# A change to a kernel

A Trainium2 kernel in raw Bass. Each change is traced through the code before it is run; then its result is given, and at the end why.

## The inputs

From the reference program:

~~~python
kernel_name = 'mk_gnn_resnorm_d2_gnn_r64_12c019'
_drawn_inputs = setup_inputs
def setup_inputs(seed: int=0):
    np.random.seed(seed)
    _w = jnp.asarray
    def _rec_inputs():
        import jax
        import jax.numpy as jnp
        _gk = jax.random.key(seed)
        x = 7.22e-05 + 1 * jax.random.normal(jax.random.fold_in(_gk, 1), (100000, 64), jnp.float32)
        src = jax.random.randint(jax.random.fold_in(_gk, 2), (50000,), 0, 100000, jnp.int32)
        dst = jnp.minimum((100000 * jax.random.uniform(jax.random.fold_in(_gk, 3), (50000,)) ** 2.0).astype(jnp.int32), 99999)
        _o = jnp.argsort(dst, stable=True)
        src = src[_o]
        dst = dst[_o]
        return (x, src, dst)
    x, src, dst = _rec_inputs()
    def _L0_gnn_setup():
        import jax, jax.numpy as jnp
        import numpy as np
        N = 2048
        IN_DIM = 64
        OUT_DIM = 64
        K = 6
        E = N * K
        key = jax.random.key(seed)
        k1, k2, k3, k4 = jax.random.split(key, 4)
        x = jax.random.normal(k1, (N, IN_DIM), dtype=jnp.float32)
        W = jax.random.normal(k2, (2 * IN_DIM, OUT_DIM), dtype=jnp.float32) / np.sqrt(2 * IN_DIM)
        b = jax.random.normal(k3, (OUT_DIM,), dtype=jnp.float32) * 0.01
        tgt = jnp.repeat(jnp.arange(N, dtype=jnp.int32), K)
        src = jax.random.randint(k4, (E,), 0, N, dtype=jnp.int32)
        edge_index = jnp.stack([tgt, src], axis=0)
        return {'x': x, 'W': W, 'b': b, 'edge_index': edge_index}
    _L0_gnn_all = _L0_gnn_setup()
    _L0_gnn_in = {k: v for k, v in _L0_gnn_all.items() if k in ('W', 'b')}
    del _L0_gnn_all
    def _L1_gnn_setup():
        import jax, jax.numpy as jnp
        import numpy as np
        N_NODES = 100000
        N_EDGES = 25000
        N_CHANNELS = 64
        HIDDEN_DIM = 32
        POLY_DEGREE = 5
        DEG_CLAMP = 1000000.0
        key = jax.random.key(seed)
        k1, k2, k3, k4, k5, k6 = jax.random.split(key, 6)
        x = jax.random.normal(k1, (N_NODES, N_CHANNELS), dtype=jnp.float32)
        edge_index = jax.random.randint(k2, (2, N_EDGES), 0, N_NODES, dtype=jnp.int32)
        fan1 = N_CHANNELS + 4
        W1 = jax.random.uniform(k3, (HIDDEN_DIM, fan1), jnp.float32, -1.0, 1.0) / np.sqrt(fan1)
        b1 = jax.random.uniform(k4, (HIDDEN_DIM,), jnp.float32, -1.0, 1.0) / np.sqrt(fan1)
        W2 = jax.random.uniform(k5, (POLY_DEGREE + 1, HIDDEN_DIM), jnp.float32, -1.0, 1.0) / np.sqrt(HIDDEN_DIM)
        b2 = jax.random.uniform(k6, (POLY_DEGREE + 1,), jnp.float32, -1.0, 1.0) / np.sqrt(HIDDEN_DIM)
        return {'x': x, 'edge_index': edge_index, 'W1': W1, 'b1': b1, 'W2': W2, 'b2': b2}
    _L1_gnn_all = _L1_gnn_setup()
    _L1_gnn_in = {k: v for k, v in _L1_gnn_all.items() if k in ('W1', 'b1', 'W2', 'b2')}
    del _L1_gnn_all
    return {'x': x, 'src': src, 'dst': dst, 'L0_gnn_W': _L0_gnn_in['W'], 'L0_gnn_b': _L0_gnn_in['b'], 'L1_gnn_W1': _L1_gnn_in['W1'], 'L1_gnn_b1': _L1_gnn_in['b1'], 'L1_gnn_W2': _L1_gnn_in['W2'], 'L1_gnn_b2': _L1_gnn_in['b2']}
def setup_inputs(seed=0):
    import zlib
    import numpy as np
    out = dict(_drawn_inputs(seed))
    spreads = {}
    factors = {'L0_gnn_b': 8.0}
    for name, (base, spread) in spreads.items():
        noise = np.random.default_rng([zlib.crc32(name.encode()), seed]).standard_normal(out[name].shape)
        drawn = base * np.exp(spread * noise) if base else spread * noise
        out[name] = jnp.asarray(drawn.astype(out[name].dtype))
    for name, factor in factors.items():
        out[name] = (out[name] * factor).astype(out[name].dtype)
    return out
~~~

## The kernel

This version passes the check below. Parts that the changes do not touch are left out, as marked.

~~~python
from contextlib import ExitStack, contextmanager
import concourse.bass as bass
from concourse import mybir
FP32, FP16, BF16 = mybir.dt.float32, mybir.dt.float16, mybir.dt.bfloat16
I32, U32, U8 = mybir.dt.int32, mybir.dt.uint32, mybir.dt.uint8
ALU = mybir.AluOpType
ACT = mybir.ActivationFunctionType
AX = mybir.AxisListType
ds = bass.ds
P = 128
N = 100000
C = 64
# ... lines 13 to 18 left out
FAR = float(1 << 20)
# ... lines 20 to 22 left out
NROW = 2 * NP
# ... lines 24 to 27 left out
GT = 4
GPOS = GT * P
NG = 100
NT = NG * GT
# ... lines 32 to 43 left out
NST = 2 * GT + KN
ROUNDS = 49
# ... lines 46 to 51 stand in the diff
def bc(ap, n):
    return ap.unsqueeze(2).to_broadcast([ap.shape[0], ap.shape[1], n])
# ... lines 54 to 56 left out
    def sem(name):
        held.append(nc.alloc_semaphore(name))
        return held[-1]
# ... lines 60 to 66 left out
        self.eng, self.sem, self.n = eng, sem, 0
# ... lines 68 to 71 left out
def settle(eng, k, *values):
    for v in values:
        eng.lower_val(v)
    eng.wait_ge(k.begun, 1)
    return values
# ... lines 77 to 79 left out
def build(nc, x, src, dst, W0, b0, W1, b1, W2, b2, out):
# ... lines 81 to 90 left out
    d.factor = dram("factor", [N, 1], FP32)
    d.tab = [dram("tab0", [NPOS + P, 2 * C], FP32), dram("tab1", [NPOS + P, 3 * C], FP32)]
    d.own = dram("own", [NPOS + P, 2 * C], FP32)
    with ExitStack() as keep:
        def sb(name, shape, dt=FP32):
            return keep.enter_context(nc.sbuf_tensor(name, shape, dt))
# ... lines 97 to 100 left out
        k.last, k.idle = (t[0:NP, :] for t in k.spare)
        k.coef, k.eps, k.rounds = sb("coef", [P, 8]), sb("eps", [P, 1]), sb("rounds", [1, 8], I32)
        k.Wd, k.Wb = sb("Wd", [P, C]), sb("Wb", [EXT, 2 * C])
        k.begun, k.late_away = nc.alloc_semaphore("begun"), nc.alloc_semaphore("late_away")
        count_and_place(nc, d, k)
        with nc.sbuf_tensor("cont", [C, NPOS + 16], U8) as cont, ExitStack() as scope:
            def sb(name, shape, dt=FP32):
                return scope.enter_context(nc.sbuf_tensor(name, shape, dt))
            k.cont = cont
            k.to, k.nd = sb("to", [P, NT], U32), sb("nd_rec", [P, NT, 4])
            k.Ds = sb("Ds", [P, NT])
# ... lines 112 to 130 left out
def count_and_place(nc, d, k):
    with ExitStack() as scope:
        def sb(name, shape, dt=FP32):
            return scope.enter_context(nc.sbuf_tensor(name, shape, dt))
        sem = scope.enter_context(semaphores(nc))
# ... lines 136 to 150 left out
        def sb(name, shape, dt=FP32):
            return front.enter_context(nc.sbuf_tensor(name, shape, dt))
# ... lines 153 to 163 left out
        vch, pch = sem("vch"), sem("pch")
        weights_in, blank_Wb = sem("weights_in"), sem("blank_Wb")
        with (nc.sbuf_tensor("ids", [P, 2, BLK, P], I32) as ids,
# ... lines 167 to 171 left out
            def _(pool):
                pool.sem_inc(k.begun, 1)
# ... lines 174 to 197 left out
            def _(act):
                act.dma_start(wa[C:, :], d.W0[0:C, :]).then_inc(weights_in, 16)
                act.dma_start(wb[C:, :], d.W0[C:2 * C, :]).then_inc(weights_in, 16)
                act.wait_ge(blank_Wb, 1)
                act.dma_start(k.Wb[0:C, 0:C], d.W0[C:2 * C, :]).then_inc(weights_in, 16)
                act.dma_start(k.Wb[C + 1:C + 2, 0:C], d.b0.unsqueeze(0)).then_inc(weights_in, 16)
                act.wait_ge(const_ready, 1)
                act.dma_start(k.Wb[C:C + 1, C:2 * C], k.ones[0:1, 0:C]).then_inc(weights_in, 16)
                act.wait_ge(weights_in, 5 * 16)
            @block.vector
            def _(dve):
# ... lines 209 to 211 left out
                dve.memset(rec0[:, :, C:EXT], float(N)).then_inc(init, 1)
# ... lines 213 to 240 left out
            def _(pe):
                pe.wait_ge(const_ready, 1)
                pe.wait_ge(rows_ready, 1)
                for which in range(2):
                    for b in range(BLK):
                        last = pe.transpose(tr_ps[:, which, b * P:(b + 1) * P], rows[:, which, b, :], k.ident[:])
                    last.then_inc(tr_done, 1)
# ... lines 248 to 267 left out
        oh_ready, oh_used, far_done, dst_ready = (
            [sem(f"{nm}{s}") for s in range(2)] for nm in ("oh_ready", "oh_used", "far_done", "dst_ready"))
# ... lines 270 to 272 left out
        pairs = lambda *names: [[sem(f"{nm}{s}") for s in range(2)] for nm in names]
        x_gathered = [sem(f"x_gathered{s}") for s in range(4)]
        with ExitStack() as inner:
            isb = lambda name, shape, dt=FP32: inner.enter_context(nc.sbuf_tensor(name, shape, dt))
# ... lines 277 to 279 left out
            far = isb("far", [P, 2, 4, NROW])
# ... lines 281 to 284 left out
            def _(dve):
                dve.memset(zero[:], 0.0).then_inc(zero_ready, 1)
                with dve.Fori(0, EB // 2) as i:
                    for u in range(2):
                        dve.wait_ge(oh_used[u], i)
                        for j in range(4):
                            t = ds(i * 2 + u + j * EB, 1)
                            dve.tensor_scalar(ohp[:, u, j], k.iota[:, 0:NROW], hi[:, 0, t], None, ALU.is_equal)
                            for w in range(2):
                                last = dve.tensor_scalar(ohc[:, u, j, w], k.iota[:], lo[:, w, t], None, ALU.is_equal)
                            last.then_inc(oh_ready[u], 1)
                link = Chain(dve, cch)
                dve.wait_ge(counted, 1)
                for w in range(3):
                    link(dve.tensor_copy(cnt[:, w].rearrange("p (h c) -> p h c", h=2), cps[w][:, :, 0:NR]))
            @block.gpsimd
            def _(pool):
                for t in range(GATHERS):
                    if t >= 4:
                        pool.wait_ge(x_gathered[t % 4], t // 4 * 16)
                    pool.indirect_dma_start(
                        out=edge_x[:, t // 4, t % 4, 0:C], out_offset=None, in_=d.x,
                        in_offset=bass.IndirectOffsetOnAxis(ap=x_at[:, t:t + 1], axis=0),
                    ).then_inc(x_gathered[t % 4], 16)
                for s in range(4):
                    pool.wait_ge(x_gathered[s], GATHERS // 4 * 16)
            @block.scalar
            def _(act):
                def dst_rows(i, u):
# ... lines 314 to 320 left out
                    act.activation(ohd[:, u], far[:, u], ACT.Relu, bias=1.0, scale=-1.0).then_inc(dst_ready[u], 1)
                act.wait_ge(init, 3)
                act.dma_start(d.x_ext[N:N + 1, :], x_pad[:]).then_inc(fills, 16)
# ... lines 324 to 330 left out
            def _(sp):
                parts = d.rec.rearrange("(p a r) f -> p a (r f)", p=P, r=REC_W)
                sp.wait_ge(init, 3)
                with sp.Fori(0, REC // P // REC_W) as c:
                    done, = settle(sp, k, c)
                    sp.wait_ge(dst_ready[0], done)
                    sp.dma_start(parts[:, ds(c, 1), :], rec0[:].rearrange("p r f -> p (r f)").unsqueeze(1)
                                 ).then_inc(rec_filled, 16)
# ... lines 339 to 361 left out
        with ExitStack() as inner:
            isb = lambda name, shape, dt=FP32: inner.enter_context(nc.sbuf_tensor(name, shape, dt))
# ... lines 364 to 379 left out
            def _(dve):
                link = Chain(dve, fch)
                def hot_bytes(i, s):
                    dve.wait_ge(picked_flag[s], i)
                    dve.tensor_tensor(ohq[:, s], k.iota[:, 0:QB].unsqueeze(1).to_broadcast([P, 4, QB]),
                                      bc(lo8[:, ds(i * 8 + s * 4, 4)], QB), ALU.is_equal).then_inc(hotq[s], 1)
# ... lines 386 to 434 left out
            def _(pool):
                for t in range(GATHERS, ET):
                    if t >= 4:
                        pool.wait_ge(x_gathered[t % 4], t // 4 * 16)
                    pool.indirect_dma_start(
                        out=edge_x[:, t // 4, t % 4, 0:C], out_offset=None, in_=d.x,
                        in_offset=bass.IndirectOffsetOnAxis(ap=x_at[:, t:t + 1], axis=0),
                    ).then_inc(x_gathered[t % 4], 16)
                for s in range(4):
                    pool.wait_ge(x_gathered[s], ET // 4 * 16)
            @block.scalar
            def _(act):
                def rows(i, s):
                    act.wait_ge(hi_in[s], i * 16 + 16)
                    act.wait_ge(hiT_ready[1 - s], i + s)
                    for h in range(2):
                        act.activation(dist[:, h], hibc[0:NP, s], ACT.Abs, bias=part[0:NP, h:h + 1]
                                       ).then_inc(dist_done[s], 1)
                    act.wait_ge(dist_done[s], i * 2 + 2)
                    act.wait_ge(looked[s], i)
                    act.activation(hiT[:, s], dist[:], ACT.Relu, bias=1.0, scale=-1.0).then_inc(hiT_ready[s], 1)
                with act.Fori(0, EB // 2) as i:
                    for s in range(2):
                        rows(i, s)
            @block.sync
            def _(sp):
                def load(i, s):
                    twice, = settle(sp, k, i * 2)
                    sp.wait_ge(dist_done[s], twice)
                    sp.dma_start(hibc[:, s], d.dst_hi_rows[ds(i * (2 * GPOS) + s * GPOS, GPOS)].partition_broadcast(P)
                                 ).then_inc(hi_in[s], 16)
                sp.wait_ge(init, 3)
                with sp.Fori(0, EB // 2) as i:
                    for s in range(2):
                        load(i, s)
                sp.wait_ge(rec_filled, REC // P // REC_W * 16)
                sp.wait_ge(fills, n_fills)
# ... lines 472 to 503 left out
        with ExitStack() as inner:
            isb = lambda name, shape, dt=FP32: inner.enter_context(nc.sbuf_tensor(name, shape, dt))
# ... lines 506 to 549 left out
            def _(act):
                act.wait_ge(pref_in, 1)
                act.activation(k.D[:], k.D[:], ACT.Sqrt).then_inc(pref_out, 1)
            @block.tensor
            def _(pe):
                pe.wait_ge(pref_in, 2)
                pe.matmul(offps[:, 0:4], k.upper[0:NP, 0:NP], tot[:], start=True, stop=True)
                pe.matmul(offps[:, 4:8], k.ones[0:NP, 0:NP], tot[:], start=True, stop=True).then_inc(pref_out, 1)
# ... lines 558 to 568 left out
        with ExitStack() as inner:
            isb = lambda name, shape, dt=FP32: inner.enter_context(nc.sbuf_tensor(name, shape, dt))
# ... lines 571 to 588 left out
            def _(sp):
# ... lines 590 to 609 left out
                sp.dma_start(d.factor.rearrange("(p c) f -> p (c f)", c=NC), k.D[:]).then_inc(factor_stored, 16)
# ... lines 611 to 636 left out
            def _(dve):
# ... lines 638 to 669 left out
                def turn(i, s, first=False):
# ... lines 671 to 728 left out
            def _(act):
# ... lines 730 to 738 left out
                def factor(i, s):
                    act.wait_ge(wide_in[s], i * 32 + 32)
                    act.wait_ge(nd_ready, 1)
                    act.activation(wide[:, s, :, D_COL:], nd_all[:, ds(i * (2 * KN) + s * KN, KN), :], ACT.Copy
                                   ).then_inc(wide_ready[s], 1)
# ... lines 744 to 805 left out
def staggered(eng, more, ns, *steps, ready=None, early=None, then=None):
    most = max(lag for lag, _ in steps)
    assert most <= ns
    for s in range(ns):
        for lag, step in steps:
# ... lines 811 to 816 left out
    with eng.Fori(0, more) as i:
        if ready:
            ready(i, i + 1)
        for s in range(ns):
            for lag, step in steps:
                step(i + 1, s - lag) if s >= lag else step(i, s - lag + ns)
    if ready:
        ready(more)
    for s in range(most):
        for lag, step in steps:
            if s < lag:
# ... lines 828 to 833 stand in the diff
        for lag, last, step in steps:
            g = t - lag
            if i is not None:
                step(i + g // ns, g % ns)
            elif 0 <= g <= last:
                step(g // ns, g % ns)
    for t in range(head * ns):
        period(t)
# ... lines 842 to 852 stand in the diff
            return scope.enter_context(nc.sbuf_tensor(f"{nm}_M", shape, dt))
        def ps(nm, shape, n=2):
            return [scope.enter_context(nc.psum_tensor(f"{nm}{s}_M", shape, FP32)) for s in range(n)]
        sem = scope.enter_context(semaphores(nc))
        def slots(*names):
            return [[sem(f"{nm}{s}_M") for s in range(NS)] for nm in names]
        ids = sb("ids", [P, NS, GT, 2])
        behind = sb("behind", [P, NS, GT, 1])
        at = sb("at", [P, NS, GT], U32)
        rows = sb("rows", [P, NS, GT, EXTW])
# ... lines 863 to 866 left out
        far_a, far_b = sb("far_a", [P, NS, GT]), sb("far_b", [P, NS, GT])
        ends = sb("ends", [P, NS, GT])
# ... lines 869 to 874 left out
        u = sb("u", [P, NS, GT, C])
        given = sb("given", [P, NS, GT, 3 * C])
# ... lines 877 to 883 stand in the diff
        marked, zT_done, xT_ready, vT_done, cont_ready = slots("marked", "zT_done", "xT_ready", "vT_done", "cont_ready")
        pen_ready, max_done, sum_done = slots("pen_ready", "max_done", "sum_done")
        far_ab, far_ready, pT_done, pairT_ready = slots("far_ab", "far_ready", "pT_done", "pairT_ready")
        back_done, u_done, small, M2_done, std_done, shift_done = slots(
            "back_done", "u_done", "small", "M2_done", "std_done", "shift_done")
        idle_ready, chunk_summed, far_back, row_ready, row_summed, row_away = slots(
# ... lines 890 to 896 stand in the diff
        M2c, total_c = k.M2[0:NP, 0:NG, 2 * GT:], k.total[0:NP, 0:NG, 2 * GT:]
        M2u = k.M2[:, 3:3 + LAST + 1, GT:2 * GT]
        def chunks(kept):
            return kept[:].rearrange("p (g n) -> p g n", n=KN)
        def all_squares(eng):
            for s in range(NS):
                eng.wait_ge(M2_done[s], NG // NS + (1 if s == 0 else 0))
# ... lines 904 to 923 left out
        def _(sp):
            by_column = d.x.rearrange("(p c) f -> p c f", c=NC)
            def load_ids(i, s):
                if not isinstance(i, int) or i:
                    before, = settle(sp, k, i * NS + (s - NS + 1))
                    sp.wait_ge(told, before)
# ... lines 930 to 936 left out
            def load_x(i, s):
# ... lines 938 to 941 left out
            def load_chunk(i, s):
                before, = settle(sp, k, i)
                sp.wait_ge(chunk_summed[s], before)
                node_dma(sp, chunk_in[s], lambda a, b: chunk[a:b, s], lambda a, b: by_column[a:b, columns(i, s), :])
            def give(i, s):
                again, = settle(sp, k, i + 1)
                sp.wait_ge(far_back[s], again)
                sp.wait_ge(row_ready[s], again)
# ... lines 950 to 956 stand in the diff
        def _(pool):
            def gather(g):
# ... lines 959 to 963 left out
                for j in range(GT):
                    pool.indirect_dma_start(
                        out=rows[:, s, j, :], out_offset=None, in_=d.x_ext,
                        in_offset=bass.IndirectOffsetOnAxis(ap=at[:, s, j:j + 1], axis=0),
                    ).then_inc(gathered[s], 16)
            def factor(t):
                pool.wait_ge(told, t // GT + 1)
                pool.indirect_dma_start(
                    out=k.Ds[:, t:t + 1], out_offset=None, in_=d.factor,
# ... lines 973 to 1006 stand in the diff
                pe.wait_ge(xT_ready[s], i + 1)
                two_before(pe, i, s, max_done)
                two_before(pe, i, s, cont_ready)
                pe.matmul(vT[s % 2][:], k.Wb[:], xT[:, s % 2], start=True, stop=True).then_inc(vT_done[s], 1)
            def best_back(i, s):
                settle(pe, k)
# ... lines 1013 to 1024 left out
            def turn(i, s):
# ... lines 1026 to 1044 left out
            def sum_chunk(i, s):
                settle(pe, k)
# ... lines 1047 to 1049 left out
            def sum_rows(i, s):
                settle(pe, k)
                pe.wait_ge(row_ready[s], i + 1)
                pe.matmul(k.sums_ps[0:GT, 0:GT * C], ends[:, s], row[:, s],
                          start=False, stop=True, skip_group_check=True).then_inc(row_summed[s], 1)
# ... lines 1055 to 1061 stand in the diff
            def turned(i, s):
                act.wait_ge(zT_done[s], i + 1)
                two_before(act, i, s, vT_done)
                act.activation(xT[0:C + 1, s % 2], zT[:], ACT.Copy).then_inc(xT_ready[s], 1)
            def follow(i, s):
                act.wait_ge(vT_done[s], i + 1)
                act.activation(k.cont[:, positions(i, s, 1)], vT[s % 2][C:2 * C, :], ACT.Copy).then_inc(cont_ready[s], 1)
            def penalty(i, s):
# ... lines 1070 to 1073 left out
            def far(i, s):
# ... lines 1075 to 1095 left out
            def make_rows(i, s):
# ... lines 1097 to 1100 left out
                for j in range(GT):
                    last = act.activation(row[:, s, j], u[:, s, j], ACT.Identity, scale=rstd[:, b, GT + j:GT + j + 1],
# ... lines 1103 to 1109 stand in the diff
        @block.vector
# ... lines 1111 to 1116 stand in the diff
            dve.memset(st[:], 0.0)
            dve.memset(given[:, :, :, 0:C], 0.0)
            dve.memset(xT[C:EXT, :, :], 1.0).then_inc(begun, 1)
            dve.memset(zero[:], 0.0).then_inc(zeroed, 1)
            dve.wait_ge(begun, 1)
            def target(i, s):
                dve.wait_ge(ids_in[s], i * 32 + 32)
                dve.wait_ge(gathered[s], i * (GT * 16))
                dve.tensor_copy(at[:, s], ids[:, s, :, 0]).then_inc(ids_ready[s], 1)
            def mark(i, s):
                dve.wait_ge(gathered[s], i * (GT * 16) + GT * 16)
                dve.tensor_tensor(rows[:, s, :, C], ids[:, s, :, 1], behind[:, s, :, 0], ALU.is_equal).then_inc(marked[s], 1)
            def far_factors(i, s):
# ... lines 1130 to 1134 left out
            def far_moments(i, s):
# ... lines 1136 to 1139 left out
                dve.scalar_tensor_tensor(k.to[:, tiles(i, s)], rows[:, s, :, C], FAR, ids[:, s, :, 1], ALU.mult, ALU.add
                                         ).then_inc(told, 1)
            def first_layer(i, s):
# ... lines 1143 to 1146 left out
            def chunk_moments(i, s):
# ... lines 1148 to 1152 left out
            def row_moments(i, s):
# ... lines 1154 to 1177 left out
            def inverse(i, s):
# ... lines 1179 to 1188 left out
            def shifts(i, s):
# ... lines 1190 to 1192 left out
                if behind_all(i, s):
                    return
# ... lines 1195 to 1206 stand in the diff
            link(dve.reciprocal(ru[:], tu[:]))
            link(dve.tensor_tensor(by_group(ru), by_group(ru), M2u, ALU.mult))
            link(dve.scalar_tensor_tensor(tu[:], k.to[:, 0:ROUNDS * 4 * HT], FAR, ru[:], ALU.is_lt, ALU.mult,
# ... lines 1210 to 1218 left out
def mixing(nc, d, k):
    F = C + 4
    with ExitStack() as own:
        def sb(nm, shape):
            return own.enter_context(nc.sbuf_tensor(nm, shape, FP32))
        blocks, part, csum, feat = sb("c_blocks", [KN, BANK]), sb("c_part", [1, BANK]), sb("c_sum", [1, C]), sb("c_feat", [1, F])
        tiny = sb("c_tiny", [1, 10])
# ... lines 1226 to 1237 stand in the diff
            sp.dma_start(b1[:], d.b1.unsqueeze(1)).then_inc(w_in, 16)
            sp.dma_start(b2[:], d.b2.unsqueeze(0)).then_inc(w_in, 16)
            with nc.allow_non_contiguous_dma(reason="192 weights, turned"):
                sp.dma_start(w2[:], d.W2.rearrange("k h -> h k")).then_inc(w_in, 16)
        @block.vector
        def _(dve):
            link = Chain(dve, vch)
            dve.tensor_tensor(blocks[:].rearrange("p (a c) -> p a c", c=C), k.sums_ps[:].rearrange("p (a c) -> p a c", c=C),
                              bc(k.ident[0:KN, 0:KN], C), ALU.mult).then_inc(to_pe, 1)
            dve.wait_ge(of_pe, 1)
            link(dve.tensor_copy(part[:], wide[:]))
            link(dve.tensor_reduce(csum[:], part[:].rearrange("p (a c) -> p c a", c=C), AX.X, ALU.add))
            dve.wait_ge(of_pe, 2)
# ... lines 1251 to 1257 left out
            dve.tensor_scalar(tiny[:, 3:4], tiny[:, 2:3], 1.0 / (total - 1), None, ALU.mult).then_inc(to_act, 1)
            dve.memset(feat[:, C + 2:C + 3], float(N))
            link(dve.memset(feat[:, C + 3:C + 4], float(E)))
            dve.wait_ge(of_act, 1)
            dve.sem_inc(to_pe, 1)
            dve.wait_ge(of_pe, 3)
            dve.wait_ge(w_in, 64)
            link(dve.scalar_tensor_tensor(prod[:], w1[:], 1.0, cps[0:HID, 0:F], ALU.mult, ALU.mult,
                                          accum_out=h[:, 0:1]))
            dve.tensor_scalar(h[:, 1:2], h[:, 0:1], b1[:], 0.0, ALU.add, ALU.max).then_inc(to_pe, 1)
            dve.wait_ge(of_pe, 4)
            link(dve.tensor_tensor(lg[:, 0:NCOEF], cps[0:1, 0:NCOEF], b2[:], ALU.add))
            link(dve.tensor_reduce(tiny[:, 4:5], lg[:, 0:NCOEF], AX.X, ALU.max))
            dve.tensor_scalar(lg[:, 0:NCOEF], lg[:, 0:NCOEF], tiny[:, 4:5], None, ALU.subtract).then_inc(to_act, 1)
            dve.wait_ge(of_act, 2)
# ... lines 1273 to 1277 left out
            dve.scalar_tensor_tensor(cf[:, 7:8], cf[:, 6:7], EPS, cf[:, 6:7], ALU.mult, ALU.mult).then_inc(to_pe, 1)
            dve.wait_ge(of_pe, 5)
            link(dve.tensor_copy(k.coef[:], cps[:, 0:8]))
        @block.scalar
        def _(act):
            act.wait_ge(to_act, 1)
            act.activation(feat[:, C + 1:C + 2], tiny[:, 3:4], ACT.Sqrt).then_inc(of_act, 1)
            act.wait_ge(to_act, 2)
            act.activation(cf[:, 0:NCOEF], lg[:, 0:NCOEF], ACT.Exp).then_inc(of_act, 1)
        @block.tensor
        def _(pe):
            pe.wait_ge(to_pe, 1)
            pe.matmul(wide[:], k.ones[0:KN, 0:1], blocks[:], start=True, stop=True).then_inc(of_pe, 1)
            pe.matmul(cps[0:1, 0:2], k.ones[:, 0:1], k.qs[:], start=True, stop=True).then_inc(of_pe, 1)
            pe.wait_ge(to_pe, 2)
            pe.matmul(cps[0:HID, 0:F], k.ones[0:1, 0:HID], feat[:], start=True, stop=True).then_inc(of_pe, 1)
            pe.wait_ge(to_pe, 3)
            pe.wait_ge(w_in, 64)
            pe.matmul(cps[0:1, 0:NCOEF], h[:, 1:2], w2[:], start=True, stop=True).then_inc(of_pe, 1)
            pe.wait_ge(to_pe, 4)
            pe.matmul(cps[:, 0:8], k.ones[0:1, 0:P], cf[:], start=True, stop=True).then_inc(of_pe, 1)
HT = 2
HPOS = HT * P
def rounds_here(eng, k):
    first = eng.value_load(k.rounds[0:1, 0:1], min_val=2, max_val=ROUNDS)
    gap = eng.value_load(k.rounds[0:1, 5:6], min_val=0, max_val=ROUNDS - 2)
    return first, gap
def near_round(i, first, gap, top=ROUNDS - 1):
# ... lines 1306 to 1314 left out
def sum_pass(nc, d, k, name, coef, gather, chunks, store=None, late=None):
    NS = 4
    first, final = coef == 5, coef == 1
    width = gather.shape[1]
    with ExitStack() as scope:
        def sb(nm, shape, dt=FP32):
            return scope.enter_context(nc.sbuf_tensor(f"{nm}_{name}", shape, dt))
        def ps(nm, shape):
            return [scope.enter_context(nc.psum_tensor(f"{nm}{s}_{name}", shape, FP32)) for s in range(NS)]
        sem = scope.enter_context(semaphores(nc))
        def slots(*names):
            return [[sem(f"{nm}{s}_{name}") for s in range(NS)] for nm in names]
# ... lines 1327 to 1337 left out
        if late:
# ... lines 1339 to 1343 left out
            l_D, l_total, l_delta, l_both, l_M2, l_std, l_rstd, l_shift = (
                sb(f"l_{nm}", [P, NS * HT]) for nm in ("D", "total", "delta", "both", "M2", "std", "rstd", "shift"))
            l_in, l_chain, l_M2_done, l_std_done, l_shift_done, l_res_ready = (
                sem(f"l_{nm}_{name}") for nm in ("in", "chain", "M2_done", "std_done", "shift_done", "res_ready"))
# ... lines 1348 to 1350 left out
        node_in, node_made, node_away = slots("node_in", "node_made", "node_away")
        near_ready, weighed_ready = slots("near_ready", "weighed_ready")
# ... lines 1353 to 1358 stand in the diff
        block = scope.enter_context(nc.Block())
        def rounds(eng):
            column = 2 if final else 0
            return eng.value_load(k.rounds[0:1, column:column + 1], min_val=2, max_val=ROUNDS)
        def placed(eng):
            if not final:
                return lambda i, top=None: i
            first, gap = rounds_here(eng, k)
            return lambda i, top=ROUNDS - 1: near_round(i, first, gap, top)
# ... lines 1368 to 1375 left out
        def _(pool):
            n = rounds(pool)
            with pool.Fori(0, n) as i:
                for s in range(NS):
                    again, before = settle(pool, k, i + 1, i)
                    pool.wait_ge(at_ready[s], again)
                    pool.wait_ge(z_ready[s], before)
                    for j in range(HT):
                        pool.indirect_dma_start(
# ... lines 1385 to 1390 stand in the diff
            c0, c1 = chunks
            def columns(i, s):
                return ds(i * (NS * KD) + (s + c0) * KD, KD)
# ... lines 1394 to 1404 left out
            if late:
                act.activation(l_to[:], k.to[:, here], ACT.Copy)
                act.wait_ge(l_M2_done, 1)
                act.activation(l_std[:], l_M2[:], ACT.Sqrt, bias=k.coef[:, 7:8], scale=1.0 / C).then_inc(l_std_done, 1)
# ... lines 1409 to 1411 left out
                                          bias=l_shift[:, j:j + 1])
                last.then_inc(l_res_ready, 1)
            turns_of_four = (c1 - c0) // NS
            if first:
                act.activation(k.dev[:], k.M2n[:], ACT.Sqrt, bias=k.coef[0:NP, 7:8], scale=1.0 / C).then_inc(dev_done, 1)
                act.wait_ge(made, 4)
            staggered(act, turns_of_four - 1, NS, (0, load), (2, result))
            for s in range(NS):
                act.wait_ge(node_away[s], turns_of_four * 32)
        @block.vector
        def _(dve):
            more, place = rounds_more(dve), placed(dve)
            if final:
                dve.tensor_scalar(Dk[:], k.nd[:, 0:ROUNDS * NS * HT, 0], k.coef[:, 1:2], None, ALU.mult)
            dve.memset(sums[:, NS - 1, HPOS - 1:HPOS], 0.0).then_inc(blank, 1)
            dve.wait_ge(blank, 1)
            def fetch(i, s):
                dve.wait_ge(gathered[s], i * (HT * 16))
                dve.tensor_copy(at[:, s], k.nd[:, position_tiles(place(i, ROUNDS), s), 1]).then_inc(at_ready[s], 1)
# ... lines 1431 to 1471 left out
            def give_back(i, s):
                dve.wait_ge(backT_done[s], i + 1)
                dve.wait_ge(away[s], i * leaves)
                of, to = backT[s][:, 0:HT * C], back[:, s].rearrange("p j c -> p (j c)")
                if first:
                    dve.wait_ge(own_in[s], i * 16 + 16)
                    dve.tensor_tensor(to, of, own[:, s].rearrange("p j c -> p (j c)"), ALU.add).then_inc(back_ready[s], 1)
                else:
                    dve.tensor_copy(to, of).then_inc(back_ready[s], 1)
            def dense_factors():
                link = Chain(dve, made)
                dve.wait_ge(dev_done, 1)
# ... lines 1484 to 1491 stand in the diff
                link(dve.tensor_scalar(l_D[:], k.Ds[:, here], k.coef[:, 1:2], None, ALU.mult))
                for j in range(NS * HT):
# ... lines 1494 to 1503 left out
            def late_shifts():
                dve.wait_ge(l_std_done, 1)
# ... lines 1506 to 1512 stand in the diff
                          (2, add_near), ready=places_ready(dve, place), **extra)
            elif first:
                staggered(dve, more, NS, (0, fetch_next), (2, weigh), (4, give_back), (3, running_sum), early=dense_factors)
            else:
                staggered(dve, more, NS, (0, fetch_next), (2, mix), (4, give_back), (2, weigh), (3, running_sum), **extra)
        @block.tensor
        def _(pe):
            def turn(i, s):
                again, before = settle(pe, k, i + 1, i)
                pe.wait_ge(z_ready[s], again)
                pe.wait_ge(scanned[s], before)
                for j in range(HT):
                    last = pe.transpose(zT[s][:, j * P:(j + 1) * P], z[:, s, j, :], k.ident[:])
                last.then_inc(zT_done[s], 1)
            def turn_back(i, s):
                again, before = settle(pe, k, i + 1, i)
                pe.wait_ge(scanned[s], again)
                pe.wait_ge(back_ready[s], before)
                for j in range(HT):
                    last = pe.transpose(backT[s][:, j * C:(j + 1) * C], sums[:, s, j * P:(j + 1) * P],
                                        k.ident[0:C, 0:C])
                last.then_inc(backT_done[s], 1)
            staggered(pe, rounds_more(pe), NS, (0, turn), (1, turn_back))
        @block.sync
        def _(sp):
# ... lines 1538 to 1541 left out
            def give(i, s):
# ... lines 1543 to 1557 left out
            if stores:
                landed, = settle(sp, k, n * leaves)
                for s in range(NS):
                    sp.wait_ge(away[s], landed)
def results(nc, d, k):
    NS = 4
    with ExitStack() as scope:
        def sb(nm, shape, dt=FP32):
            return scope.enter_context(nc.sbuf_tensor(f"{nm}_L", shape, dt))
        sem = scope.enter_context(semaphores(nc))
        def slots(*names):
            return [[sem(f"{nm}{s}_L") for s in range(NS)] for nm in names]
        to = sb("to", [P, NS, HT], U32)
# ... lines 1571 to 1582 left out
        block = scope.enter_context(nc.Block())
        def rounds(eng):
# ... lines 1585 to 1590 left out
        def _(sp):
            def load(i, at, s):
                before, = settle(sp, k, i)
                sp.wait_ge(y_done[s], before)
                sp.dma_start(both_own[:, s], position_rows(d.own, at, s)).then_inc(own_in[s], 16)
            n, (first, gap) = rounds(sp), rounds_here(sp, k)
            with sp.Fori(0, n) as i:
                at = near_round(i, first, gap)
                for s in range(NS):
                    load(i, at, s)
            with sp.Fori(0, rounds_other(sp)) as i:
                at = other_round(i, first, gap, n)
                for s in range(NS):
                    load(i + n, at, s)
        @block.gpsimd
        def _(pool):
            end = rounds_end(pool)
# ... lines 1608 to 1623 left out
            landed, = settle(pool, k, end * (HT * 16))
            for s in range(NS):
                pool.wait_ge(away[s], landed)
        @block.scalar
        def _(act):
            def target(i, at, s):
                act.wait_ge(away[s], i * (HT * 16))
                act.activation(to[:, s], k.to[:, position_tiles(at, s)], ACT.Copy).then_inc(to_ready[s], 1)
            def deviation(i, s):
                act.wait_ge(M2_done[s], i + 1)
                act.wait_ge(shift_done[s], i)
                act.activation(std[:, s], M2[:, s], ACT.Sqrt, bias=k.coef[:, 7:8], scale=1.0 / C).then_inc(std_done[s], 1)
# ... lines 1636 to 1655 left out
        def _(dve):
            n, (first, gap) = rounds(dve), rounds_here(dve, k)
            used = ROUNDS * NS * HT
            dve.memset(Dc[:, used:], 0.0).then_inc(blank, 1)
            dve.tensor_scalar(Dc[:, 0:used], k.Ds[:, 0:used], k.coef[:, 1:2], None, ALU.mult).then_inc(blank, 1)
# ... lines 1661 to 1688 left out
            def shifts(i, s):
# ... lines 1690 to 1723 left out
~~~

## The check

Each version is built for the chip and then run in the instruction-level simulator with its race detector on. The run must end, and the outputs must be finite and agree with the reference within bounds. A version can fail by a data race, a semaphore race, a deadlock, NaN or inf, wrong values, a read of memory that it has not written, or a refusal by the build. The simulator fills memory that was never written with NaN and refuses most reads of bytes that still belong to an earlier tile.

## Change 1, to the kernel above

~~~diff
--- before.py
+++ after.py
@@ -46,6 +46,7 @@
 TAIL_W = (NPOS + P - ROUNDS * 1024) * 3 * C // P
 SPLIT = (0, 112, NP)
 EARLY_D = 138
+EDGE_D = 108
 D_GT = 3
 GATHERS = 220
 LATE = 1
@@ -828,6 +829,7 @@
                 step(more, s - lag + ns)
 def pipeline(eng, groups, ns, *steps):
     most = max(lag for lag, _, _ in steps)
+    end = max(lag + last for lag, last, _ in steps) + 1
     head = -(-most // ns)
     assert all(last >= groups - 1 - lag for lag, last, _ in steps)
     def period(t, i=None):
@@ -842,11 +844,12 @@
     with eng.Fori(head, groups // ns) as i:
         for s in range(ns):
             period(s, i)
-    for t in range(groups, groups + most):
+    for t in range(groups, end):
         period(t)
 def edge_pass(nc, d, k):
     NS = 4
     LAST = NG - 3
+    LOOPED = NG - NS
     assert (NG - 2) * GPOS >= E and NG * KN == NC
     with ExitStack() as scope:
         def sb(nm, shape, dt=FP32):
@@ -877,7 +880,6 @@
         row, far_sum = given[:, :, :, 2 * C:3 * C], given[:, :, :, C:2 * C]
         zero = sb("zero", [P, BANK], BF16)
         ru, tu = sb("c_ru", [P, ROUNDS * 4 * HT]), sb("c_tu", [P, ROUNDS * 4 * HT])
-        d_at, d_got = sb("d_at", [P, D_GT], U32), sb("d_got", [P, D_GT])
         zT, vT, pT = ps("zT", [C + 1, BANK], 1)[0], ps("vT", [2 * C, BANK]), ps("pT", [P, BANK])
         back = ps("back", [P, GT, P])
         ids_in, x_in, chunk_in, ids_ready, gathered = slots("ids_in", "x_in", "chunk_in", "ids_ready", "gathered")
@@ -890,7 +892,7 @@
             "idle_ready", "chunk_summed", "far_back", "row_ready", "row_summed", "row_away")
         zeroed, begun, told, d_blank = sem("zeroed_M"), sem("begun_M"), sem("told_M"), sem("d_blank_M")
         dev_done, mch = sem("dev_done_M"), sem("mch_M")
-        d_all, d_ready, d_in, d_kept = (sem(f"{nm}_M") for nm in ("d_all", "d_ready", "d_in", "d_kept"))
+        d_all = sem("d_all_M")
         block = scope.enter_context(nc.Block())
         FAR_ST, CH_ST = slice(0, GT), slice(2 * GT, NST)
         SMALL = 5
@@ -950,7 +952,7 @@
                 sp.dma_start(records(d.tab[1], i, s), given[:, s]).then_inc(row_away[s], 16)
                 sp.dma_start(records(d.tab[0], i, s), given[:, s, :, 0:2 * C]).then_inc(row_away[s], 16)
                 sp.dma_start(records(d.own, i, s), given[:, s, :, C:3 * C]).then_inc(row_away[s], 16)
-            pipeline(sp, NG, NS, (0, NG - 1, load_ids), (1, NG - 1, load_chunk), (2, LAST, load_x), (8, LAST, give))
+            pipeline(sp, LOOPED, NS, (0, LAST, load_ids), (1, NG - 1, load_chunk), (2, LAST, load_x), (8, LAST, give))
             for s in range(NS):
                 sp.wait_ge(row_away[s], (LAST // NS + (1 if s <= LAST % NS else 0)) * 48)
         @block.gpsimd
@@ -973,34 +975,17 @@
                     in_offset=bass.IndirectOffsetOnAxis(ap=k.to[:, t:t + 1], axis=0),
                     bounds_check=N - 1, oob_is_err=False,
                 ).then_inc(d_all, 16)
-            pool.memset(d_got[:], 1.0)
             pool.memset(k.Ds[:], 1e6).then_inc(d_blank, 1)
             pool.wait_ge(d_blank, 1)
             asked = 0
-            for g in range(NG):
+            for g in range(LAST + 1):
                 gather(g)
-                upto = max(0, (g - 8) * D_GT * 4 // 9)
+                upto = min(EDGE_D, max(0, (g - 8) * EDGE_D // (LAST - 8)))
                 for t in range(asked, upto):
                     factor(t)
                 asked = max(asked, upto)
-            for t in range(asked, EARLY_D):
-                factor(t)
-            pool.wait_ge(d_all, EARLY_D * 16)
-            pool.wait_ge(told, NG)
-            with pool.Fori(0, pool.value_load(k.rounds[0:1, 7:8], min_val=1, max_val=(NT - EARLY_D) // D_GT)) as i:
-                issued, landed, at_tile = settle(pool, k, i + 1, i * (16 * D_GT) + 16 * D_GT, i * D_GT + EARLY_D)
-                pool.tensor_copy(d_at[:], k.to[:, ds(at_tile, D_GT)]).then_inc(d_ready, 1)
-                pool.wait_ge(k.begun, 1)
-                pool.wait_ge(d_ready, issued)
-                for j in range(D_GT):
-                    pool.indirect_dma_start(
-                        out=d_got[:, j:j + 1], out_offset=None, in_=d.factor,
-                        in_offset=bass.IndirectOffsetOnAxis(ap=d_at[:, j:j + 1], axis=0),
-                        bounds_check=N - 1, oob_is_err=False,
-                    ).then_inc(d_in, 16)
-                pool.wait_ge(d_in, landed)
-                pool.tensor_copy(k.Ds[:, ds(at_tile, D_GT)], d_got[:]).then_inc(d_kept, 1)
-                pool.wait_ge(d_kept, issued)
+            pool.wait_ge(d_all, EDGE_D * 16)
+            pool.wait_ge(told, LAST + 1)
         @block.tensor
         def _(pe):
             def product(i, s):
@@ -1055,7 +1040,7 @@
             pe.wait_ge(begun, 1)
             pe.wait_ge(zeroed, 1)
             pe.matmul(k.sums_ps[:], zero[:, 0:KN], zero[:], start=True, stop=True)
-            pipeline(pe, NG, NS, (4, LAST, product), (8, LAST, sum_rows), (3, LAST, turn), (5, LAST, best_back),
+            pipeline(pe, LOOPED, NS, (4, LAST, product), (8, LAST, sum_rows), (3, LAST, turn), (5, LAST, best_back),
                      (4, LAST, combine), (5, LAST, sums_back), (4, NG - 1, sum_chunk))
         @block.scalar
         def _(act):
@@ -1103,7 +1088,7 @@
                                           bias=shift[:, b, GT + j:GT + j + 1])
                 last.then_inc(row_ready[s], 1)
             act.wait_ge(begun, 1)
-            pipeline(act, NG, NS, (4, LAST, follow), (4, LAST, penalty), (4, LAST, far), (3, LAST, turned),
+            pipeline(act, LOOPED, NS, (4, LAST, follow), (4, LAST, penalty), (4, LAST, far), (3, LAST, turned),
                      (7, LAST, make_rows), (4, LAST, pair_turned), (6, LAST, give_sums), (3, NG, deviation))
             all_squares(act)
             act.activation(chunks(k.dev), M2c, ACT.Sqrt, bias=k.eps[0:NP, :], scale=1.0 / C).then_inc(dev_done, 1)
@@ -1111,6 +1096,8 @@
         def _(dve):
             dve.memset(k.cont[:, 0:1], 0)
             dve.memset(k.cont[:, (LAST + 1) * GPOS:], 0)
+            dve.memset(k.nd[:, (LAST + 1) * GT:, :], 0.0)
+            dve.memset(k.to[:, (LAST + 1) * GT:], int(FAR))
             dve.memset(lowest[:], NEG)
             dve.memset(best[:, NS - 1, GPOS - 1:GPOS], 0.0)
             dve.memset(sums[:, NS - 1, GPOS - 1:GPOS], 0.0)
@@ -1195,12 +1182,12 @@
                 dve.wait_ge(chunk_summed[s], i)
                 dve.tensor_tensor(idle_r[:, s], rstd[0:NP, s, CH_ST], k.idle[:, columns(i, s)], ALU.mult
                                   ).then_inc(idle_ready[s], 1)
-            pipeline(dve, NG, NS, (1, NG - 1, target), (3, NG - 1, mark), (4, NG, inverse), (6, LAST, first_layer), (4, NG, shifts),
-                     (4, LAST, far_factors), (3, NG - 1, far_moments), (6, LAST, row_moments), (3, NG, chunk_moments),
+            pipeline(dve, LOOPED, NS, (1, LAST, target), (3, LAST, mark), (4, NG, inverse), (6, LAST, first_layer), (4, NG, shifts),
+                     (4, LAST, far_factors), (3, LAST, far_moments), (6, LAST, row_moments), (3, NG, chunk_moments),
                      (3, NG, moments), (4, LAST, running_max), (4, LAST, running_sum))
             link = Chain(dve, mch)
             all_squares(dve)
-            dve.wait_ge(told, NG)
+            dve.wait_ge(told, LAST + 1)
             link(dve.memset(k.qs[:], 0.0))
             by_group = lambda kept: kept[:].rearrange("p (g n) -> p g n", n=GT)
             link(dve.tensor_scalar(by_group(tu), M2u, 1.0 / C, EPS, ALU.mult, ALU.add))
@@ -1226,12 +1213,21 @@
         w1, b1, prod, h = sb("c_w1", [HID, F]), sb("c_b1", [HID, 1]), sb("c_prod", [HID, F]), sb("c_h", [HID, 2])
         w2, b2, lg, cf = sb("c_w2", [HID, NCOEF]), sb("c_b2", [1, NCOEF]), sb("c_lg", [1, 8]), sb("c_cf", [1, 8])
         sem = own.enter_context(semaphores(nc))
-        w_in, vch, to_pe, of_pe, to_act, of_act = (
-            sem(x) for x in ("c_w_in", "c_vch", "c_to_pe", "c_of_pe", "c_to_act", "c_of_act"))
+        w_in, vch, to_pe, of_pe, to_act, of_act, d_rest = (
+            sem(x) for x in ("c_w_in", "c_vch", "c_to_pe", "c_of_pe", "c_to_act", "c_of_act", "c_d_rest"))
         cps = own.enter_context(nc.psum_tensor("c_ps", [P, BANK], FP32))
         wide = own.enter_context(nc.psum_tensor("c_wide", [1, BANK], FP32))
         block = own.enter_context(nc.Block())
         total = float(N * C)
+        @block.gpsimd
+        def _(pool):
+            for t in range(EDGE_D, EARLY_D):
+                pool.indirect_dma_start(
+                    out=k.Ds[:, t:t + 1], out_offset=None, in_=d.factor,
+                    in_offset=bass.IndirectOffsetOnAxis(ap=k.to[:, t:t + 1], axis=0),
+                    bounds_check=N - 1, oob_is_err=False,
+                ).then_inc(d_rest, 16)
+            pool.wait_ge(d_rest, (EARLY_D - EDGE_D) * 16)
         @block.sync
         def _(sp):
             sp.dma_start(w1[:], d.W1).then_inc(w_in, 16)
@@ -1353,6 +1349,10 @@
         blank = sem(f"blank_{name}")
         if first:
             dev_done, made = sem("dev_done_H5"), sem("made_H5")
+            d_at, d_got = sb("d_at", [P, D_GT], U32), sb("d_got", [P, D_GT])
+            d_blank, d_ready, d_in, d_kept = (sem(f"{nm}_H5") for nm in ("d_blank", "d_ready", "d_in", "d_kept"))
+        scaling = coef == 4
+        scaled = sem(f"scaled_{name}")
         stores = [t[:, C:2 * C] for t in d.tab] if first else [] if final else [store]
         own_sums = d.own[:, 0:C] if final else d.tab[0][:, C:2 * C]
         leaves = 16 * len(stores)
@@ -1385,6 +1385,23 @@
                             out=rows[:, s, j, :], out_offset=None, in_=gather,
                             in_offset=bass.IndirectOffsetOnAxis(ap=at[:, s, j:j + 1], axis=0),
                         ).then_inc(gathered[s], 16)
+            if first:
+                pool.memset(d_got[:], 1.0).then_inc(d_blank, 1)
+                pool.wait_ge(d_blank, 1)
+                with pool.Fori(0, pool.value_load(k.rounds[0:1, 7:8], min_val=1, max_val=(NT - EARLY_D) // D_GT)) as i:
+                    issued, landed, at_tile = settle(pool, k, i + 1, i * (16 * D_GT) + 16 * D_GT, i * D_GT + EARLY_D)
+                    pool.tensor_copy(d_at[:], k.to[:, ds(at_tile, D_GT)]).then_inc(d_ready, 1)
+                    pool.wait_ge(k.begun, 1)
+                    pool.wait_ge(d_ready, issued)
+                    for j in range(D_GT):
+                        pool.indirect_dma_start(
+                            out=d_got[:, j:j + 1], out_offset=None, in_=d.factor,
+                            in_offset=bass.IndirectOffsetOnAxis(ap=d_at[:, j:j + 1], axis=0),
+                            bounds_check=N - 1, oob_is_err=False,
+                        ).then_inc(d_in, 16)
+                    pool.wait_ge(d_in, landed)
+                    pool.tensor_copy(k.Ds[:, ds(at_tile, D_GT)], d_got[:]).then_inc(d_kept, 1)
+                    pool.wait_ge(d_kept, issued)
         @block.scalar
         def _(act):
             by_column = (d.x.rearrange("(p c) f -> p c f", c=NC), d.out.rearrange("(p c) f -> p c f", c=NC))
@@ -1484,8 +1501,10 @@
                 link(dve.reciprocal(k.t[:], k.dev[:]))
                 link(dve.tensor_tensor(k.M2n[:], k.rn[:], k.t[:], ALU.mult))
                 link(dve.tensor_tensor(k.mean2[:], k.mean2[:], k.t[:], ALU.mult))
+            def scale_factors():
                 used = ROUNDS * NS * HT
-                link(dve.tensor_scalar(k.Ds[:, 0:used], k.Ds[:, 0:used], k.coef[:, 6:7], None, ALU.mult))
+                dve.tensor_scalar(k.Ds[:, 0:used], k.Ds[:, 0:used], k.coef[:, 6:7], None, ALU.mult).then_inc(scaled, 1)
+                dve.wait_ge(scaled, 1)
             def late_moments():
                 link = Chain(dve, l_chain)
                 dve.wait_ge(l_in, 32)
@@ -1506,7 +1525,7 @@
                 dve.reciprocal(l_rstd[:], l_std[:]).then_inc(l_chain, 1)
                 dve.wait_ge(l_chain, 6)
                 dve.scalar_tensor_tensor(l_shift[:], l_total[:], -0.5, l_rstd[:], ALU.mult, ALU.mult).then_inc(l_shift_done, 1)
-            extra = dict(early=late_moments, then=late_shifts) if late else {}
+            extra = dict(early=late_moments, then=late_shifts) if late else dict(early=scale_factors) if scaling else {}
             fetch(0, 0)
             if final:
                 staggered(dve, more, NS, (0, fetch_next), (2, mix), (4, keep_ahead), (2, weigh_both), (3, running_sum),
~~~

### Trace

1. Hunks in order.
- `EDGE_D = 108` is added.
- `pipeline`: `end = max(lag + last) + 1`; the tail now runs `range(groups, end)`.
- `edge_pass`: `LOOPED = NG - NS` = 96. `d_at`, `d_got` and the semaphores `d_ready`, `d_in`, `d_kept` leave.
- SP: `load_ids` last group 99 becomes LAST = 97.
- Pool: gathers g = 0..97, 108 factor tiles, the dynamic loop leaves; the waits become `d_all` 1728 and `told` 98.
- PE and ACT: loop length 96.
- DVE: memsets of the `k.nd` and `k.to` tails; `target`, `mark`, `far_moments` end at 97; `told` wait is 98.
- `mixing`: a Pool block gathers tiles 108..137 of `k.Ds` under `d_rest`.
- `sum_pass` first: `d_at`, `d_got`, four semaphores; new `scaling`, `scaled`.
- Pool of the first pass: the dynamic factor loop arrives.
- DVE: the `k.Ds` scaling leaves `dense_factors` and becomes `scale_factors`, run as `early` when coef is 4.

2. Pipeline trips. On SP most = 8, head = 2, so t = 0..7 is unrolled, i runs 2..23 (t = 8..95), and the tail is t = 96..105 since end = 8 + 97 + 1 = 106. At t = 95 the lag-0 step handles g = 95, within 97. At t = 105 `give` handles g = 97. For DVE, lag 4 with last NG = 100 gives end = 105, so `shifts` reaches g = 100 at t = 104. The assertion `last >= groups - 1 - lag` needs 95 at most. Every step still gets each g from 0 to its last exactly once.

3. Do the edge counts still add up? `told` is incremented by `far_moments`, now 98 times; Pool and DVE wait for `LAST + 1` = 98. Gathers run g = 0..97, matched by `target` and `mark`. `all_squares` wants 26 on slot 0 and 25 elsewhere from `moments`, g = 0..100, which is unchanged. The bodies of `moments` and `chunk_moments` for g = 98, 99 are left out; the printed M2 view for rows takes `GT:2 * GT` and the far statistics are in `slice(0, GT)`, so the unused far statistics of those groups are not in `k.qs` through `M2u`. Counts agree.

4. Pool factor progress. At g = 97, upto = min(108, 89 * 108 // 89) = 108; at g = 50, 42 * 108 // 89 = 50 tiles, whose last wait is `told` >= 49 // 4 + 1 = 13. Group 13 lies far behind gather 50, so this wait cannot hold up what it needs. `d_all` ends at 108 * 16 = 1728. No cycle here.

5. Tail memsets. `(LAST + 1) * GT` = 392; NT = 400, so columns 392..399 are written. `ROUNDS * NS * HT` = 392 too, hence the scaled and result range excludes them, while a fetch of round 49 reads `k.nd` column 1 as 0, a valid row. `k.to` gets 1048576, above N - 1, which the bounded gather skips. Both are plain VectorE writes to SBUF, legal. Their writers for groups 98 and 99 in left-out lines cannot be judged further.

6. `mixing` on Pool. Thirty gathers write distinct columns 108..137 and the wait is 30 * 16 = 480. They read `k.to`, complete once DVE passed `told` 98, and write columns whose memset Pool waited for by `d_blank`. No other printed instruction of `mixing` touches `k.Ds`. Closed by `pool.wait_ge(d_rest, ...)`.

7. Moved dynamic loop. `d_got` is blanked and waited for. Trip i = 0: `d_at` copy, wait `d_ready` 1, three gathers, wait `d_in` 48, copy into `k.Ds` 138..140, wait `d_kept` 1. Trip i = 1 waits 2, 96, 2. At the bound of 87 trips the last tile is 138 + 261 - 1 = 398, inside 400. Reuse of `d_got` is held back by `d_kept`, and reuse of `d_at` by `d_in`. Does DVE touch `k.Ds` in this pass? Its scaling was moved out, so the concurrency is cleared by that removal.

8. `scale_factors`. It multiplies `k.Ds` by `coef[:, 6:7]` in place, increments `scaled` once and waits for 1. A pass with `late` takes `late_moments` instead; which pass is late is left out, so nothing is claimed for that choice.

9. What did the removed chained instruction feed? In `dense_factors`, `link = Chain(dve, made)`. The listing numbers this function's `link` line 1482 and `dve.wait_ge(dev_done, 1)` line 1483; the hunk starts at 1484 with the reciprocal, so no line is hidden between. Before the change the links were:
- `k.t` reciprocal, `made` = 1
- `k.M2n`, 2
- `k.mean2`, 3
- `k.Ds` scaling, 4
After it only three links remain.

10. Who waits on `made`? ScalarE, in the first pass: after the `k.dev` activation with `.then_inc(dev_done, 1)` stands `act.wait_ge(made, 4)`. No hunk touches that line. The call body of `Chain` is left out; its counter starts at 0, and the old four links matched the 4 exactly, one increment per link. The new semaphore `scaled` is a different name, incremented in another pass. So `made` stops at 3.

11. Consequence. ScalarE stays at `made` >= 4 and never enters `staggered(act, turns_of_four - 1, ...)`. Its node results and the `node_away` waits are never reached, and the block of the first sum pass cannot end. The Trainium skill's hang page names an unsatisfiable semaphore wait as a usual cause of a kernel-level hang. The wait depends on no data or schedule: it fails on each run.

12. Could an earlier fault win? Steps 2 to 6 found the edge pass and `mixing` complete in count. Left-out lines might hold another increment of `made`, though a second contributor would have made the old count exceed 4. The certain fault is the short count, so the forecast is that the run stops in the first sum pass with ScalarE waiting for a fourth increment.

Verdict before the run: it deadlocks (chance of passing: 4 in 100).

### Result

The version deadlocked.

~~~text
DeadlockException: Deadlock detected!
simulate(): machine quiescent with 5 timeline(s) still parked — deadlock:
  The program has branches, so an instruction said to be still to come may never run.
  Core 0: ACT is stuck at I-9640 (EventSemaphore, just before kernel.py:80): made_H5 (Sem164) is 3 and must be >= 4. Everything found on this core that adds to it has run; DVE I-9811 (TensorTensor, kernel.py:1503) is the last in program order.
  Core 0: PE is stuck at I-10390 (EventSemaphore, just after kernel.py:1551): barrier_Pool_Activation_PE_DVE_SP_release (Sem97) is 0 and must be >= 1. PL I-10397 (EventSemaphore, just before kernel.py:62) would add 4, but comes 1 instruction after I-10396, where PL is stuck; 11 more instructions would add to it.
  Core 0: PL is stuck at I-10396 (EventSemaphore, just before kernel.py:62): barrier_Pool_Activation_PE_DVE_SP_gather (Sem96) is 3 and must be >= 4. ACT I-10387 (Drain) would add 1, but comes 120 instructions after I-9640, where ACT is stuck; 44 more instructions would add to it.
  Core 0: DVE is stuck at I-10392 (EventSemaphore, just after kernel.py:1495): barrier_Pool_Activation_PE_DVE_SP_release (Sem97) is 0 and must be >= 1. PL I-10397 (EventSemaphore, just before kernel.py:62) would add 4, but comes 1 instruction after I-10396, where PL is stuck; 11 more instructions would add to it.
  ... the rest is left out
~~~

## Trying a fix

Steps 9 to 11 found this fault: ACT at I-9640 needs made_H5 at 4, DVE's last increment, I-9811 at line 1503, leaves 3, and the other printed engines stand at the block's barrier. The repair must make `act.wait_ge(made, 4)` ask for the three remaining links.

~~~diff
--- before.py
+++ after.py
@@ -1432,5 +1432,5 @@
             if first:
                 act.activation(k.dev[:], k.M2n[:], ACT.Sqrt, bias=k.coef[0:NP, 7:8], scale=1.0 / C).then_inc(dev_done, 1)
-                act.wait_ge(made, 4)
+                act.wait_ge(made, 3)
             staggered(act, turns_of_four - 1, NS, (0, load), (2, result))
             for s in range(NS):
~~~

The third link is the `k.mean2` product, so a wait for 3 still covers `k.M2n` and `k.mean2`, and the fourth value concerned only `k.Ds`. The deadlock should go. What remains is whatever the stop hid: the choice of pass for `late`, which could displace `scale_factors`, and left-out readers of `k.Ds` in the first pass. Both look intended, so a pass is likely but not certain. Chance of passing: 84 in 100.

The patched version passed the check.

The run confirms that the third link satisfies ACT's wait and that no second failure was hidden; the patched version was not run on a chip. The patch cures the fault: it adds no order and gives up no part of the change. The forecast's doubts about the `late` pass and readers of `k.Ds` concern left-out lines; the pass reports no fault there, but does not show which pass is late. No other printed wait on `made` needs mending.

## Why change 1 failed

A wait must not ask for more increments than can reach it. The rule comes from the code and the message. Before the change the `k.Ds` scaling was itself a link on `made`, and that fourth increment met the wait. A chip would hang too, since the Trainium skill lists unsatisfiable semaphore waits among the causes of kernel hangs; not run there.

The trace in hindsight. The forecast was right, and steps 9 to 11 decided it. Step 10 leaned on the left-out body of `Chain` for one increment per link; the message bears out the total of 3 and the absence of another contributor. Step 12's own argument for that absence is weak: `wait_ge` asks for at least 4, so a higher old count would have passed as well. Step 7's view that DVE leaves `k.Ds` alone in the first pass rests in part on left-out lines, and step 8 leaves open which pass is late; the patched version keeps that code and passes. The edge-pass counts in steps 2 to 4 recount correctly: 98 for `told`, 1728 for `d_all`, and 26 or 25 for `M2_done`.

To carry over. When an instruction that increments a semaphore is removed, or moves to another pass or another semaphore, recount the increments left on the old one and compare them with the count in each wait on it, on other engines too.
